# Adaptive-norm causal attention block followed by a top-4 routed expert layer

A Trainium2 kernel in Tile, and a series of changes to it. Each change is traced through the code, then its result is given.

The kernel handles 16 blocks of 512 tokens in two parts. In the attention part, `opening` and the `prologue` generators write rotated queries, keys and values to the DRAM tiles `qd`, `kd` and `vd`, `load` brings them back unit by unit, and `finish` and `send` route each finished block of the first phase into the expert rows `xs`; the `send` of a second-phase block is pulled in the expert part. In the expert part, each step loads two expert tiles, `inner_a`, `inner_b` and `give` compute them and scatter results to `yd`, and `back` adds the shared expert and combines the blocks of the first phase. PE, Activation, DVE and Pool instructions keep the order of the code under `manual_schedule`, while generators held in `Background` queues are pulled in between to fill gaps. Reads and writes of tiles, DRAM tiles included, are ordered by tracked dependencies, save between scatters declared independent of one another, and each pool tag limits how many of its tiles live at once.

## The inputs

The reference program's inputs, by name, type and shape:

~~~text
L0_attn_x: float32 [4, 2048, 256]
L0_attn_qkv_w: float32 [256, 768]
L0_attn_qkv_b: float32 [768]
L0_attn_out_w: float32 [256, 256]
L0_attn_out_b: float32 [256]
L0_ffn_gate_w: float32 [16, 256]
L0_ffn_gate_bias: float32 [16]
L0_ffn_w1: float32 [16, 192, 256]
L0_ffn_w2: float32 [16, 256, 192]
L0_ffn_w3: float32 [16, 192, 256]
L0_ffn_ws1: float32 [192, 256]
L0_ffn_ws2: float32 [256, 192]
L0_ffn_ws3: float32 [192, 256]
L0_c: float32 [4, 256]
L0_wmod: float32 [256, 1536]
~~~

## The kernel

This version passes the check below. Parts that the changes do not touch are left out, as marked.

~~~python
from contextlib import ExitStack
import concourse.bass as bass
import concourse.tile as tile
from concourse import mybir
from concourse.masks import make_causal_mask, make_identity
from concourse._compat import with_exitstack
F32 = mybir.dt.float32
FR = mybir.dt.float32r
BF = mybir.dt.bfloat16
U32 = mybir.dt.uint32
I32 = mybir.dt.int32
AF = mybir.ActivationFunctionType
ALU = mybir.AluOpType
AX = mybir.AxisListType
P = 128
B, T, D = 4, 2048, 256
H, HD = 16, 16
NG = 4
BT = 512
HB = BT // 2
NQ = T // BT
NB = B * NQ
E, I = 16, 192
EW = 2 * 2 * I + 2 * D
N = B * T
TT = 256
TC = TT // P
PHASES = (range(NB - NQ), range(NB - NQ, NB))
ROW = D + 4 + 4 + 8
VG = 4 * (HD + 1) + 16
SCALE = HD**-0.5
EPS = 1e-5
NEG = -1e30
class Budget:
    def __init__(self):
        self.bank, self.vector, self.pool = 1, 0.0, 0.0
    def step(self, vector, pool):
        self.bank = 1
        self.vector = min(self.vector + vector, 2.0)
        self.pool = min(self.pool + pool, 2.5)
    def has(self, need):
        bank, vector, pool = need
        return bank <= self.bank and (not vector or self.vector > 0) and (not pool or self.pool > 0)
    def take(self, need):
        bank, vector, pool = need
        self.bank -= bank
        self.vector -= vector
        self.pool -= pool
class Background:
# ... lines 50 to 54 left out
    def add(self, gen):
        self.queue.append(gen)
        if len(self.queue) == 1:
            self.ready()
    def ready(self):
        if self.queue:
            self.need = next(self.queue[0])
    def pull(self, n=1):
        while n > 0 and self.queue:
            self.budget.take(self.need)
            n -= 1
            self.pulled += 1
            try:
                self.need = next(self.queue[0])
            except StopIteration:
                self.queue.pop(0)
                self.ready()
    def fill(self, n=99):
        while n > 0 and self.queue and self.budget.has(self.need):
            self.pull(1)
            n -= 1
    def drain(self):
        while self.queue:
            self.pull(1)
class Phase:
    def __init__(self, blocks):
        self.blocks = blocks
        self.tokens = len(blocks) * BT
        self.region = self.tokens + TT
        self.pairs = -(-((4 * self.tokens + E * (TT - 1)) // TT) // 2)
        self.usual = -(-(4 * self.tokens + E * TT // 2) // (2 * TT))
@with_exitstack
# ... lines 87 to 103 left out
):
    nc = tc.nc
    PSUM = bass.MemoryType.PSUM
    EN = mybir.EngineType
    const = ctx.enter_context(tc.tile_pool(name="const", bufs=1))
    dram = ctx.enter_context(tc.tile_pool(name="dram", bufs=1, space=bass.MemoryType.DRAM))
    ident = const.tile([P, P], F32, name="ident")
    make_identity(nc, ident)
    mhalf = const.tile([P, 4], F32, name="mhalf")
    nc.vector.memset(mhalf, -0.5)
    cT = const.tile([P, 2, B], F32, name="cT")
    nc.sync.dma_start(cT, c)
    gwT = const.tile([P, 2, E], F32, name="gwT")
    gbias = const.tile([P, E], F32, name="gbias")
    bef = const.tile([P, E, E], F32, name="bef")
    sml = const.tile([P, 2 + len(PHASES), E], F32, name="sml")
    befb = const.tile([P, E, E], BF, name="befb")
    iota, steps = (sml[:, k, :] for k in range(2))
    iota_p = const.tile([P, 1], F32, name="iota_p")
    nc.gpsimd.iota(iota_p, [[0, 1]], base=0, channel_multiplier=1, allow_small_or_imprecise_dtypes=True)
    earlier = const.tile([P, P], BF, name="earlier")
# ... lines 125 to 129 left out
    ones = const.tile([P, P], BF, name="ones")
# ... lines 131 to 133 left out
    for k, ph in enumerate(phases):
        ph.xs = dram.tile([E * ph.region, ROW], F32, name=f"xs{k}")
        ph.yd = dram.tile([4 * ph.tokens + 2 * ph.pairs * TT, D], F32, name=f"yd{k}")
        ph.first = sml[:, 2 + k, :]
        ph.run = const.tile([P, E], F32, name=f"run{k}")
        ph.name = str(k)
    aside = const.tile([P, 2, TC], F32, name="aside")
# ... lines 141 to 144 left out
    four = const.tile([P, 4], F32, name="four")
# ... lines 146 to 148 left out
    zeros = const.tile([P, ROW], F32, name="zeros")
    mod = const.tile([P, 4, B], F32, name="mod")
    rowd = dram.tile([B, 4 * D], F32, name="rowd")
    def later_constants():
        nc.sync.dma_start(gwT, gate_w)
        nc.sync.dma_start(gbias, gate_bias.partition_broadcast(P))
        nc.sync.dma_start(bef, before.partition_broadcast(P))
        nc.sync.dma_start(sml, small.partition_broadcast(P))
        nc.vector.tensor_copy(befb, bef)
        for ph in phases:
            nc.vector.tensor_copy(ph.run, ph.first)
    x1d = [dram.tile([P, 4 * D], F32, name=f"x1d{n}") for n in range(NB)]
    hTd = [dram.tile([P, 2 * BT], F32, name=f"hTd{n}") for n in range(NB)]
    rowx = const.tile([P, NB, 4, 4], U32, name="rowx")
    between = const.tile([1, 1], F32, name="between")
    def run(gen):
        while True:
            try:
                next(gen)
            except StopIteration as end_:
                return end_.value
    def normalise(xb, pools, xn, apart=1):
        mv = pools.tile([P, 4, 2], F32, tag="mv", name="mv")
        for t in range(4):
            yield 0, 0.6, 0
            st = pools.tile([P, 6], F32, tag="bst", name="bst")
            nc.vector.bn_stats(st, xb[:, t, :])
            nc.vector.bn_aggr(mv[:, t, :], st)
        yield 0, 0.2, 1.0
        rs = pools.tile([P, 4], F32, tag="rs", name="rs")
        nc.vector.tensor_scalar_add(rs, mv[:, :, 1], EPS)
        nc.gpsimd.tensor_tensor(rs, rs, mhalf, ALU.pow)
        for _ in range(apart):
            yield 0, 0, 0
        for t in range(4):
            if t % 2 == 0:
                yield 0, 0.9, 0
            nc.vector.tensor_scalar(
                xn[:, t, :], xb[:, t, :], mv[:, t, 0:1], rs[:, t : t + 1], ALU.subtract, ALU.mult
            )
        return xn
    def transposed(rows, to, pools, psum, tag, evict):
        hT = pools.tile([P, 2, BT], F32, tag=to, name=to, bufs=1)
        for k in range(2):
            if k:
                yield 1, 0, 0
            pt = psum.tile([P, BT], F32, tag=tag, name="pt")
# ... lines 196 to 201 left out
    def route(lg, tp, apart):
        sc = tp.tile([P, 4, E], F32, tag="sc", name="sc")
# ... lines 204 to 207 left out
        sb = tp.tile([P, 4, E], F32, tag="sb", name="sb")
# ... lines 209 to 211 left out
        prs = tp.tile([P, 16, 6], F32, tag="prs", name="prs", bufs=1)
# ... lines 213 to 215 left out
        gs = tp.tile([P, 4, 4], F32, tag="gs", name="gs")
        nc.vector.tensor_reduce(gs.rearrange("p t g -> p (t g)"), prs, AX.X, ALU.max)
        yield 0, 0.8, 0
        def ranks(v, k, allowed):
# ... lines 220 to 223 left out
            gt = tp.tile(full, BF, tag=f"gt{k}", name=f"gt{k}", bufs=1)
# ... lines 225 to 227 left out
            eq = tp.tile(full, BF, tag=f"eq{k}", name=f"eq{k}", bufs=1)
# ... lines 229 to 241 left out
            rk = tp.tile([P, 4, k], F32, tag=f"rk{k}", name=f"rk{k}")
# ... lines 243 to 245 left out
        am = tp.tile([P, 4, E], BF, tag="am", name="am")
# ... lines 247 to 256 left out
        ch = tp.tile([P, 4, E], F32, tag="ch", name="ch")
        nc.vector.scalar_tensor_tensor(ch, re, 4.0, am, ALU.is_lt, ALU.mult)
        w = tp.tile([P, 4, E], F32, tag="w", name="w")
        nc.vector.tensor_mul(w, ch, sc)
        den = tp.tile([P, 4], F32, tag="den", name="den")
# ... lines 262 to 269 left out
    def send(n, xp, tp, psum, tag, apart=1):
        def wait():
            for _ in range(apart):
                yield 0, 0, 0
        ph = phase_of[n]
        yield 0, 0, 0
        row = xp.tile([P, 4, ROW], F32, tag="xs", name="row")
        xb = row[:, :, :D]
        nc.sync.dma_start(xb, x1d[n].rearrange("p (t d) -> p t d", d=D))
        if modbs[1] != n // NQ:
            modbs[1] = n // NQ
            modb = tp.tile([P, 2, D], F32, tag="modb", name="modb", bufs=1)
# ... lines 282 to 296 left out
        def evict(to, pt, k):
            nc.scalar.copy(to, pt)
# ... lines 299 to 302 left out
        lg = psum.tile([P, 4, E], F32, tag=tag, name="lg")
# ... lines 304 to 314 left out
        chb = tp.tile([P, 4, E], BF, tag="chb", name="chb")
# ... lines 316 to 318 left out
        pk = psum.tile([P, 5, E], F32, tag=tag, name="pk")
# ... lines 320 to 334 left out
        pos = tp.tile([P, 4, E], F32, tag="pos", name="pos")
# ... lines 336 to 339 left out
        sel = tp.tile(full, F32, tag="sel", name="sel", bufs=1)
# ... lines 341 to 348 left out
        for of, to in (
            (pos.unsqueeze(2).to_broadcast(full), None),
            (w.unsqueeze(2).to_broadcast(full), row[:, :, D + 4 : D + 8]),
            (iotas, row[:, :, D : D + 4]),
        ):
            yield 0, 1.0, 0
            each = tp.tile(full, F32, tag="each", name="each", bufs=1)
            nc.vector.tensor_mul(each, sel, of)
            if to is None:
                got = tp.tile([P, 4, 4], F32, tag="got", name="got", bufs=1)
                nc.vector.tensor_reduce(got, each, AX.X, ALU.add)
                nc.vector.tensor_copy(rowx[:, n], got)
            else:
                nc.vector.tensor_reduce(to, each, AX.X, ALU.add)
        nc.vector.tensor_scalar_add(
            row[:, :, D + 8 :],
            four.unsqueeze(2).to_broadcast([P, 4, 8]),
            4.0 * (n - ph.blocks[0]) * BT,
        )
        yield 0, 0, 0
        for t in range(4):
            for j in range(4):
                yield 0, 0, 1.1
                s_ = nc.gpsimd.indirect_dma_start(
                    out=ph.xs[:, :],
                    out_offset=bass.IndirectOffsetOnAxis(ap=rowx[:, n, t, j : j + 1], axis=0),
                    in_=row[:, t, :],
                    in_offset=None,
                )
                group = "rows" + ph.name
# ... lines 379 to 381 left out
    tabs = ctx.enter_context(tc.tile_pool(name="tabs", bufs=1))
    beyond = tabs.tile([P, 1], F32, name="beyond")
    beyondi = tabs.tile([P, 1], I32, name="beyondi")
    def find_tiles(ph):
        pairs = ph.pairs
        def small_tile(name, shape):
            return tabs.tile(shape, F32, tag=name, name=name)
# ... lines 389 to 456 left out
        tabi = tabs.tile([P, 2, 3], I32, tag="tabi", name="tabi")
        nc.vector.tensor_copy(tabi, tab)
        tabd = dram.tile([pairs, 6], I32, name="tabd" + ph.name)
        nc.sync.dma_start(tabd, tabi[:pairs].rearrange("p c k -> p (c k)"))
        ph.table = tabs.tile([P, pairs, 2, 3], I32, name="table" + ph.name)
# ... lines 462 to 468 left out
        ph.whose = tabs.tile([P, pairs, 2], F32, name="whose" + ph.name)
        nc.vector.tensor_copy(ph.whose, ph.table[:, :, :, 2])
    qd = [dram.tile([2 * NG * P, BT], F32, name=f"qd{n}") for n in range(NB)]
    kd = [dram.tile([2 * NG * P, BT], F32, name=f"kd{n}") for n in range(NB)]
    vd = [dram.tile([P, NG, 4, VG], F32, name=f"vd{n}") for n in range(NB)]
    with ExitStack() as actx:
        acst = actx.enter_context(tc.tile_pool(name="acst", bufs=1))
        kvp = actx.enter_context(tc.tile_pool(name="kv", bufs=3))
        xp = actx.enter_context(tc.tile_pool(name="xa", bufs=1))
        tp = actx.enter_context(tc.tile_pool(name="ta", bufs=2))
        ep = actx.enter_context(tc.tile_pool(name="ea", bufs=4))
        psp = actx.enter_context(tc.tile_pool(name="ps", bufs=3, space=PSUM))
        pop = actx.enter_context(tc.tile_pool(name="po", bufs=1, space=PSUM))
        wps = actx.enter_context(tc.tile_pool(name="wps", bufs=1, space=PSUM))
        actx.enter_context(tc.manual_schedule(engines={EN.PE, EN.Activation, EN.DVE, EN.Pool}))
        idb = acst.tile([P, P], BF, name="idb")
        nc.vector.tensor_copy(idb, ident)
        mask = acst.tile([P, 4, P], BF, name="mask")
# ... lines 487 to 489 left out
        pick = acst.tile([P, P], BF, name="pick")
# ... lines 491 to 494 left out
        for n in range(2):
            t_ = acst.tile([P, 4, 4, 2 + NQ], F32, name=f"mparts{n}")
            nc.gpsimd.memset(t_, NEG)
            mparts.append(t_)
            t_ = acst.tile([P, 4, P], BF, name=f"mb{n}")
            nc.gpsimd.memset(t_, 0.0)
            mbs.append(t_)
        wqkv = acst.tile([P, 2, 3 * D], F32, name="wqkv")
        bqkv = acst.tile([P, 3 * D], F32, name="bqkv")
        rp = acst.tile([P, T // P, 2, 2, HD // 2], F32, name="rp")
        wo = acst.tile([P, 2, D], F32, name="wo")
        ob = acst.tile([P, D], F32, name="ob")
        def values(t_):
            vh = t_[:, :, :, : 4 * (HD + 1)].rearrange("p g t (h e) -> p g t h e", e=HD + 1)
            nc.gpsimd.memset(t_, 0.0)
            for g in range(NG):
                nc.gpsimd.memset(vh[:, g, :, :, 0:1], 1.0)
            return t_, vh
        va_new, vh = values(acst.tile([P, NG, 4, VG], F32, name="va"))
        def store(n, cols, high, low, queues):
            for c_ in range(4):
                to = (qd, kd)[c_ // 2][n].rearrange("(h part d) t -> part h d t", part=4, d=HD)
                to = to[:, 8 * (c_ % 2) : 8 * (c_ % 2) + 8]
                for part in range(4):
                    of = (high, low, *((high, low) if c_ < 2 else (low, high)))[part]
                    queues[part % 2].dma_start(to[part][:, :, cols], of[:, c_, :].bitcast(F32))
        FIRST = 2
        def opening():
            full = [P, 2 * H, 2, HD // 2]
            xbs = [xp.tile([P, 4, D], F32, tag=tag, name="xb") for tag in ("xp", "xf")]
            wm = kvp.tile([P, 2, 6 * D], F32, tag="kt", name="wm")
            wms = wmod.rearrange("(k p) n -> p k n", p=P)
            def fetch(n):
                nc.sync.dma_start(
                    xbs[n], x[n * BT : (n + 1) * BT, :].rearrange("(t p) d -> p t d", p=P)
                )
            nc.sync.dma_start(wm[:, :, : 2 * D], wms[:, :, : 2 * D])
# ... lines 532 to 535 left out
            for n in range(1, FIRST):
                fetch(n)
            nc.sync.dma_start(wm[:, :, 2 * D :], wms[:, :, 2 * D :])
            sg = acst.tile([P, 2, B], F32, name="sg")
            nc.scalar.activation(sg, cT, AF.Sigmoid)
            nc.vector.tensor_mul(sg, sg, cT)
            def modulation():
                pm = wps.tile([P, 4, B], F32, tag="w", name="pm")
                for m in range(4):
                    for k in range(2):
                        nc.tensor.matmul(
                            pm[:, m, :],
                            lhsT=wm[:, k, m * P : (m + 1) * P],
                            rhs=sg[:, k, :],
                            start=(k == 0),
                            stop=(k == 1),
                        )
                nc.vector.tensor_copy(mod, pm)
                nc.vector.tensor_scalar_add(mod[:, 2:4, :], mod[:, 2:4, :], 1.0)
            def gate(g):
                sign = tp.tile([B, D], F32, tag="garow", name="sign", bufs=1)
                nc.vector.tensor_scalar(sign, g, 0.0, 2.0, ALU.is_ge, ALU.mult)
                nc.vector.tensor_scalar_add(sign, sign, -1.0)
                mag = tp.tile([B, D], F32, tag="obg", name="mag", bufs=1)
# ... lines 560 to 563 left out
            def modulation_rows():
                rows = xp.tile([B, 4, D], F32, tag="xs", name="rows")
                for m in range(2):
                    pr = wps.tile([B, 2, D], F32, tag="w", name="pr")
                    for k in range(2):
                        nc.tensor.matmul(
                            pr.rearrange("b m d -> b (m d)"),
                            lhsT=sg[:, k, :],
                            rhs=wm[:, k, (2 + 2 * m) * D : (4 + 2 * m) * D],
                            start=(k == 0),
                            stop=(k == 1),
                        )
                    nc.vector.tensor_copy(rows[:, 2 * m : 2 * m + 2, :], pr)
                nc.vector.tensor_scalar_add(rows[:, 2, :], rows[:, 2, :], 1.0)
                gate(rows[:, 0, :])
                gate(rows[:, 3, :])
                nc.sync.dma_start(rowd, rows.rearrange("b m d -> b (m d)"))
            hTs, vs, hls, qks, rots = {}, {}, {}, {}, {}
            def turned(n):
                def evict(to, pt, k):
                    nc.scalar.activation(
                        to, pt, AF.Identity, bias=mod[:, k, 0:1], scale=mod[:, 2 + k, 0:1]
                    )
                hTs[n] = run(
                    transposed(xbs[n], ("hT", "hT2", "aT")[n % 3], tp, pop, "po", evict)
                )
            def project(i):
                n, t = divmod(i, 4)
                if t == 0:
                    if n % 3:
                        t_ = kvp.tile([P, T // P, VG], F32, tag="vg", name="v0")
                        vs[n] = values(t_.rearrange("p (g t) e -> p g t e", t=4))
                    else:
                        vs[n] = va_new, vh
                ps = psp.tile([P, 2, BT], F32, tag="s", name="first")
                for to, cols in ((ps[:, 0], slice(0, 2 * D)), (ps[:, 1, :D], slice(2 * D, 3 * D))):
                    for k in range(2):
                        nc.tensor.matmul(
                            to,
                            lhsT=hTs[n][:, k, t * P : (t + 1) * P],
                            rhs=wqkv[:, k, cols],
                            start=(k == 0),
                            stop=(k == 1),
                        )
                qk = ep.tile([P, 2, BT], F32, tag="e", name="qk0")
                nc.vector.tensor_add(qk[:, 0], ps[:, 0], bqkv[:, : 2 * D])
                nc.vector.tensor_add(
                    vs[n][1][:, :, t, :, 1:],
                    ps[:, 1, :D].rearrange("p (g h e) -> p g h e", g=NG, e=HD),
                    bqkv[:, 2 * D :].rearrange("p (g h e) -> p g h e", g=NG, e=HD),
                )
                qks[i] = qk
                if t == 3:
                    nc.sync.dma_start(vd[n], vs[n][0])
            def rotate(i):
                n, t = divmod(i, 4)
                qk = qks.pop(i)
                parts = qk[:, 0].rearrange("p (h e two) -> p h e two", e=HD // 2, two=2)
                prod = []
                for s, eng in enumerate((nc.gpsimd, nc.vector)):
                    r_ = tp.tile(full, F32, tag=f"r{s}", name=f"r{s}", bufs=1)
                    eng.tensor_tensor(
                        r_,
                        parts[:, :, :, s].unsqueeze(2).to_broadcast(full),
                        rp[:, 4 * n + t, s].unsqueeze(1).to_broadcast(full),
                        ALU.mult,
                    )
                    prod.append(r_.rearrange("p h a e -> p h (a e)"))
                xr = qk[:, 1].rearrange("p (h d) -> p h d", d=HD)
                nc.vector.tensor_add(xr, prod[0], prod[1])
                rots[i] = xr
            def split(i):
                n, t = divmod(i, 4)
                xr = rots.pop(i)
                if t == 0:
                    t_ = kvp.tile([P, 2, T], FR, tag="kt", name="hl")
                    hls[n] = t_.rearrange("p k (c t) -> p k c t", t=BT)
                pt = wps.tile([P, 4, P], F32, tag="w", name="ptq")
                for c_ in range(4):
                    nc.tensor.transpose(
                        pt[:, c_, :],
                        xr[:, 8 * c_ : 8 * c_ + 8, :].rearrange("p h d -> p (h d)"),
                        ident,
                    )
                high, low = hls[n][:, 0], hls[n][:, 1]
                cols = slice(t * P, (t + 1) * P)
                nc.scalar.copy(high[:, :, cols], pt)
                whole = tp.tile([P, 4, P], F32, tag="whole", name="whole", bufs=1)
                nc.scalar.copy(whole, pt)
                nc.gpsimd.tensor_tensor(
                    low[:, :, cols], whole, high[:, :, cols].bitcast(F32), ALU.subtract
                )
                if n == 0 and t % 2:
                    at = slice((t - 1) * P, (t + 1) * P)
                    store(n, at, high[:, :, at], low[:, :, at], (nc.sync, nc.sync))
                elif t == 3:
                    store(n, slice(0, BT), high, low, (nc.sync, nc.sync))
            run(normalise(xbs[0], tp, xbs[0]))
            modulation()
            turned(0)
            run(normalise(xbs[1], tp, xbs[1]))
            project(0)
            project(1)
            rotate(0)
            project(2)
            for i in range(4 * FIRST):
                n, t = divmod(i, 4)
                if i + 1 < 4 * FIRST:
                    rotate(i + 1)
                if t == 0 and n + 1 < FIRST:
                    turned(n + 1)
                if i + 3 < 4 * FIRST:
                    project(i + 3)
                split(i)
                if i == 3:
                    modulation_rows()
                yield i
        def prologue(n):
            b, qb = divmod(n, NQ)
            yield 0, 0, 0
            xb = xp.tile([P, 4, D], F32, tag="xp", name="xb")
            nc.sync.dma_start(xb, x[n * BT : (n + 1) * BT, :].rearrange("(t p) d -> p t d", p=P))
            for _ in range(3):
                yield 0, 0, 0
            xn = yield from normalise(xb, tp, xb)
            yield 1, 0, 0
            def evict(to, pt, k):
# ... lines 691 to 700 left out
            def high_low(t, pt):
                if t % 2 == 0:
                    parts_[0] = tuple(
                        tp.tile([P, 4, HB], FR, tag=name, name=name, bufs=1)
# ... lines 705 to 708 left out
                whole = tp.tile([P, 4, P], F32, tag="whole", name="whole", bufs=1)
                nc.scalar.copy(whole, pt)
                return cols, whole
            def lower(cols, whole, high, low):
                nc.gpsimd.tensor_tensor(
                    low[:, :, cols], whole, high[:, :, cols].bitcast(F32), ALU.subtract
                )
            def halved(half, high, low):
                store(n, slice(half * HB, (half + 1) * HB), high, low, (nc.sync, nc.sync))
            for t in range(4):
                lT = [hT[:, k, t * P : (t + 1) * P] for k in range(2)]
                yield 1, 0.7, 0
                pq = wps.tile([P, BT], F32, tag="w", name="pq")
# ... lines 722 to 725 left out
                qk = tp.tile([P, 2 * D], F32, tag="qk", name="qk", bufs=1)
# ... lines 727 to 733 left out
                pv = wps.tile([P, D], F32, tag="w", name="pv")
# ... lines 735 to 746 left out
                for s in range(2):
                    yield 0, 0, 1.3
                    r_ = tp.tile(full, F32, tag=f"r{s}", name=f"r{s}", bufs=1)
# ... lines 750 to 761 left out
                pt = wps.tile([P, 4, P], F32, tag="w", name="ptq")
# ... lines 763 to 776 left out
        PIECES = 48
# ... lines 778 to 782 left out
        def pairs(rows, g):
            return rows[2 * g * P : (2 * g + 2) * P, :].rearrange("(q p) t -> p q t", p=P)
        def load(u):
            qt = kvp.tile([P, 2, 2, BT], FR, tag="qt", name="qt")
            for k, (n, g) in enumerate(units[u]):
                nc.sync.dma_start(qt[:, k].bitcast(F32), pairs(qd[n], g))
                qts[n, g] = qt[:, k]
            b, qb = divmod(n, NQ)
            kt = kvp.tile([P, 2, T], FR, tag="kt", name="kt")
            va = kvp.tile([P, T // P, VG], F32, tag="vg", name="vg")
            for kb in range(qb + 1):
                m = b * NQ + kb
                nc.sync.dma_start(
                    kt[:, :, kb * BT : (kb + 1) * BT].bitcast(F32), pairs(kd[m], g)
                )
                nc.sync.dma_start(va[:, 4 * kb : 4 * kb + 4, :], vd[m][:, g])
            for n, g in units[u]:
                kts[n, g], vas[n, g] = kt, va
        mts, turns = {}, []
        def row_max(n, g):
# ... lines 803 to 807 left out
            for q in range(2):
# ... lines 809 to 819 left out
                def best(ps, to, width):
                    nc.vector.tensor_reduce(to, ps[:, :, :width], AX.X, ALU.max)
                mine = parts[:, 2 * q : 2 * q + 2]
                for kb in range(qb):
                    for t in range(4):
                        yield 0, 1.15, 0
                        ps = psp.tile([P, 2, BT], F32, tag="s", name="ps")
# ... lines 827 to 829 left out
                ps = psp.tile([P, 2, BT], F32, tag="s", name="ps")
# ... lines 831 to 847 left out
                for t in range(1, 4):
                    yield 0, 0.15 + 0.27 * t, 0
                    ps = psp.tile([P, 2, BT], F32, tag="s", name="ps")
# ... lines 851 to 853 left out
            negm = tp.tile([P, 2, 2, 4], F32, tag="negm", name="negm")
# ... lines 855 to 867 left out
        def max_rows(n, g, mb):
            yield 0, 0, 0
            yield 1, 0, 0
            pm = wps.tile([P, 2, BT], BF, tag="w", name="pmx")
            for t in range(4):
                nc.tensor.transpose(pm[:, 0, t * P : (t + 1) * P], mb[:, t, :], idb)
            mt = tp.tile([P, BT], BF, tag="mt", name="mt", bufs=3)
            nc.scalar.copy(mt, pm[:, 0, :])
            mts[n, g] = mt
        def max_pieces(unit):
            return sum(8 * (n % NQ + 1) + 1 for n, g in unit)
        atoks = {}
        def divided(n, g, osb):
            yield 0, 0, 0
            yield 1, 0.7, 0
            if g == 0:
                while len(atoks) > 1:
                    ends.pull(1)
                atoks[n] = tp.tile([P, 4, D], F32, tag="atok", name="atok")
            pt = wps.tile([P, 4, P], F32, tag="w", name="pot")
# ... lines 888 to 890 left out
            rl = tp.tile([P, 4, 4], F32, tag="rl", name="rl")
# ... lines 892 to 901 left out
        def finish(n):
            b = n // NQ
            yield 0, 0, 0
            if gates.get("batch") != b:
                gates["batch"] = b
                garow = tp.tile([P, D], F32, tag="garow", name="garow", bufs=1)
                nc.sync.dma_start(garow, rowd[b, :D].partition_broadcast(P))
                wog = tp.tile([P, 2, D], F32, tag="wog", name="wog", bufs=1)
# ... lines 910 to 912 left out
                obg = tp.tile([P, D], F32, tag="obg", name="obg", bufs=1)
# ... lines 914 to 916 left out
            xb = xp.tile([P, 4, D], F32, tag="xf", name="xb")
            nc.sync.dma_start(xb, x[n * BT : (n + 1) * BT, :].rearrange("(t p) d -> p t d", p=P))
            yield 1, 0, 0
            def evict(to, pt, k):
                nc.scalar.copy(to, pt)
# ... lines 922 to 929 left out
            for t2 in range(2):
                yield 1, 0.7, 0
                ps = wps.tile([P, 2, D], F32, tag="w", name="pj")
                for t in range(2):
                    at = (2 * t2 + t) * P
                    for k in range(2):
                        nc.tensor.matmul(
                            ps[:, t, :],
                            lhsT=aT[:, k, at : at + P],
                            rhs=wog[:, k, :],
                            start=(k == 0),
                            stop=(k == 1),
                        )
                nc.vector.tensor_add(xb[:, halves[t2]], xb[:, halves[t2]], ps)
            nc.sync.dma_start(x1d[n], xb.rearrange("p t d -> p (t d)"))
            if phase_of[n] is phases[0]:
                after.add(send(n, xp, tp, wps, "w"))
                finished.append(n)
                if len(finished) == len(phases[0].blocks):
                    after.add(find_tiles(phases[0]))
        budget = Budget()
        ahead, maxes, after_max, over, ends, after = (Background(budget) for _ in range(6))
        for i in opening():
            if i == 3:
                load(0)
                load(1)
        maxes.add(row_max(*units[0][0]))
        maxes.drain()
        after_max.drain()
        later_constants()
# ... lines 960 to 963 left out
        def heads():
            for ph in phases:
                for e in range(E):
                    yield 0, 0, 0
                    yield 0, 0, 0
                    yield 0, 0, 0.1
                    nc.gpsimd.memset(zeros[:, 0:1], 0.0)
                    nc.sync.dma_start(
                        ph.xs[e * ph.region : e * ph.region + TT, :].rearrange(
                            "(p t) d -> p t d", p=P
                        ),
                        zeros.unsqueeze(1).to_broadcast([P, TC, ROW]),
                    )
        after.add(heads())
        for n in range(FIRST, NQ):
            ahead.add(prologue(n))
        for n in range(NQ, NB, NQ):
            for k in (1, 2, 0, 3):
                ahead.add(prologue(n + k))
        need, starts = [], [0]
        order = [n for n in range(FIRST, NQ)]
        order += [n + k for n in range(NQ, NB, NQ) for k in (1, 2, 0, 3)]
        for u, unit in enumerate(units):
            b, qb = divmod(unit[-1][0], NQ)
            blocks = [b * NQ + k for k in range(qb + 1)]
            need.append(max([order.index(n) + 1 for n in blocks if n in order] + [0]))
            starts.append(starts[-1] + sum(4 * (n % NQ + 1) for n, g in unit))
        marks = [(0, 0)]
        for u in range(len(units)):
            step = starts[u - 1] - (starts[u - 1] - starts[u - 2]) // 3 if u > 1 else 0
            if need[u] > marks[-1][1]:
                marks.append((step, need[u]))
        def due(at):
            for (a0, v0), (a1, v1) in zip(marks, marks[1:]):
                if at <= a1:
                    return int(-(-PIECES * (v0 + (v1 - v0) * (at - a0) / (a1 - a0)) // 1))
            return PIECES * marks[-1][1]
        def weigh(step):
            n, g, k_, nkt, off, es, va = step
            if k_ == 0:
                pos_[0] = pop.tile([P, BT], F32, tag="po", name="po")
# ... lines 1005 to 1013 left out
            if k_ == nkt - 1:
                over.drain()
                osb = tp.tile([P, BT], F32, tag="osb", name="osb", bufs=1)
# ... lines 1017 to 1021 left out
        for u, unit in enumerate(units):
# ... lines 1023 to 1041 left out
            for s_, (n, g, k_, nkt, off) in enumerate(steps_):
# ... lines 1043 to 1049 left out
                es = [ep.tile([P, 2, BT], F32, tag="e", name="e") for q in range(2)]
                sts = [psp.tile([P, 2, BT], F32, tag="s", name="st") for q in range(2)]
# ... lines 1052 to 1101 left out
    wp = ctx.enter_context(tc.tile_pool(name="wexp", bufs=4))
    xp = ctx.enter_context(tc.tile_pool(name="xm", bufs=2))
    tp = ctx.enter_context(tc.tile_pool(name="tm", bufs=2))
    hp = ctx.enter_context(tc.tile_pool(name="hm", bufs=3))
    lp = ctx.enter_context(tc.tile_pool(name="late", bufs=1))
    banks = ctx.enter_context(tc.tile_pool(name="banks", bufs=8, space=PSUM))
    ctx.enter_context(tc.manual_schedule(engines={EN.PE, EN.Activation, EN.DVE, EN.Pool}))
    wsh = hp.tile([P, EW], F32, name="wsh", bufs=1)
    nc.sync.dma_start(wsh, w_all[E])
    gbs = hp.tile([P, B, D], F32, name="gbs", bufs=1)
    for b in range(B):
        nc.sync.dma_start(gbs[:, b, :], rowd[b, 3 * D :].partition_broadcast(P))
    def bank(name, shape=(P, 2 * TT)):
        return banks.tile(list(shape), F32, tag="b", name=name)
# ... lines 1116 to 1119 left out
    issued = []
    def entry(ph, i, c_, k, high):
        with ExitStack() as s_:
            if issued:
                s_.enter_context(tc.issue_after(issued[-1].ins))
            return nc.sync.value_load(
                ph.table[0:1, i, c_, k : k + 1], min_val=0, max_val=high
            )
    def load(m):
        ph, i = pairs[m]
        wt = wp.tile([P, 2, EW], F32, tag="wt", name="wt")
        xt = xp.tile([P, 2, TC, ROW], F32, tag="xt", name="xt", bufs=5)
        for c_ in range(2):
            e = entry(ph, i, c_, 0, E - 1)
            nc.sync.dma_start(wt[:, c_, :], w_all[bass.ds(e, 1), :, :].rearrange("o p n -> (o p) n"))
            r = entry(ph, i, c_, 1, E * ph.region - TT)
            d_ = nc.sync.dma_start(
                xt[:, c_].rearrange("p t d -> p (t d)"),
                ph.xs[bass.ds(r, TT), :].rearrange("(p t) d -> p (t d)", p=P),
            )
            issued.append(d_)
        wts_[m], xts[m] = wt, xt
    def turn(m, other=lambda: None):
        xt = xts[m].rearrange("p c t r -> p (c t) r")
        xT = tp.tile([P, 2, 2 * TT], F32, tag="xT", name="xT")
        for k in range(2):
            pt = bank("ptx")
            for t in range(2 * TC):
                nc.tensor.transpose(
                    pt[:, t * P : (t + 1) * P], xt[:, t, k * P : (k + 1) * P], ident
                )
            if k:
                nc.vector.tensor_copy(xT[:, k, :], pt)
            else:
                nc.scalar.copy(xT[:, k, :], pt)
                other()
        xTs[m] = xT
    def gate_up(wt, xT, cols):
        ps = bank("gu")
        for k in range(2):
            for c_ in range(2):
                nc.tensor.matmul(
                    ps[:, c_ * TT : (c_ + 1) * TT],
                    lhsT=wt[:, c_, k * 2 * I + cols : k * 2 * I + cols + P],
                    rhs=xT[:, k, c_ * TT : (c_ + 1) * TT],
                    start=(k == 0 and c_ == 0),
                    stop=(k == 1),
                    skip_group_check=True,
                )
        return ps
    def silu_mul(to, g, u):
        nc.scalar.activation(to, g, AF.Sigmoid)
        nc.vector.tensor_mul(to, to, g)
        nc.vector.tensor_mul(to, to, u)
    def inner_a(wt, xT, other=lambda: None):
        g = gate_up(wt, xT, 0)
        other()
        u = gate_up(wt, xT, P)
        ha = hp.tile([P, 2 * TT], F32, tag="ha", name="ha")
        silu_mul(ha, g, u)
        return ha
    def inner_b(wt, xT):
        gu = gate_up(wt, xT, 2 * P)
        hb = hp.tile([P, TT], F32, tag="hb", name="hb")
        for half in range(2):
            cols = slice(half * TT, (half + 1) * TT)
            silu_mul(hb[64 * half : 64 * half + 64, :], gu[:64, cols], gu[64:, cols])
        return hb
    def outer(wt, ha, hb):
        pss = [bank(f"y{half}", (P, 2, D)) for half in range(2)]
        for half in range(2):
            for t in range(2):
                at_ = (2 * half + t) * P
                nc.tensor.matmul(
                    pss[half][:, t, :],
                    lhsT=ha[:, at_ : at_ + P],
                    rhs=wt[:, half, 4 * I : 4 * I + D],
                    start=(t == 0),
                    stop=False,
# ... lines 1199 to 1212 left out
    def give(m, ha, hb):
        ph, i = pairs[m]
        xt = xts.pop(m)
        full = [P, 2, TC, 4]
        here = tp.tile(full, F32, tag="here", name="here")
        nc.vector.tensor_tensor(
            here,
            xt[:, :, :, D : D + 4],
            ph.whose[:, i, :].unsqueeze(2).unsqueeze(3).to_broadcast(full),
            ALU.is_equal,
        )
        picked = []
        for k, of in enumerate(
            (
                xt[:, :, :, D + 4 : D + 8],
                iota[:, 1:5].unsqueeze(1).unsqueeze(2).to_broadcast(full),
            )
        ):
            each = tp.tile(full, F32, tag=f"is{k}", name=f"is{k}")
            nc.vector.tensor_mul(each, here, of)
            got = tp.tile([P, 2, TC], F32, tag=f"of{k}", name=f"of{k}")
            nc.vector.tensor_reduce(got, each, AX.X, ALU.add)
            picked.append(got)
        w, slot = picked
        off = float(4 * ph.tokens + 2 * i * TT)
        to = tp.tile([P, 2, TC], U32, tag="to", name="to")
        there = tp.tile([P, 2, TC], F32, tag="there", name="there")
        nc.vector.tensor_add(there, slot, xt[:, :, :, D + 8])
        nc.vector.scalar_tensor_tensor(
            there, there, off, aside, ALU.subtract, ALU.subtract
        )
        nc.vector.scalar_tensor_tensor(there, slot, 0.0, there, ALU.is_gt, ALU.mult)
        nc.vector.scalar_tensor_tensor(to, there, off, aside, ALU.add, ALU.add)
        w, to = w.rearrange("p c t -> p (c t)"), to.rearrange("p c t -> p (c t)")
        yt = hp.tile([P, 2 * TC, D], F32, tag="yt", name="yt")
        pss = outer(wts_.pop(m), ha, hb)
        for t in range(2 * TC):
            ps = pss[t // 2][:, t % 2, :]
            if t < 2:
                nc.scalar.activation(yt[:, t, :], ps, AF.Copy, scale=w[:, t : t + 1])
            else:
                nc.vector.tensor_scalar(yt[:, t, :], ps, w[:, t : t + 1], None, ALU.mult)
        for t in range(2 * TC):
            s_ = nc.gpsimd.indirect_dma_start(
                out=ph.yd[:, :],
                out_offset=bass.IndirectOffsetOnAxis(ap=to[:, t : t + 1], axis=0),
                in_=yt[:, t, :],
                in_offset=None,
            )
            group = "results" + ph.name
            tc.declare_no_dep(s_.ins, group=group, reason="rows are distinct")
            tc.add_to_no_dep_group(group, s_.ins)
            nc.gpsimd.memset(between, 0.0)
    bases, results = {}, {}
    def fetch(n):
        hT = xp.tile([P, 2, BT], F32, tag="hTs", name="hTs")
        nc.sync.dma_start(hT.rearrange("p k t -> p (k t)"), hTd[n])
        base = xp.tile([P, 4, D], F32, tag="base", name="base", bufs=5)
        nc.sync.dma_start(base.rearrange("p t d -> p (t d)"), x1d[n])
        bases[n] = base
        return hT
    def collect(n):
        ph = phase_of[n]
        at = 4 * (n - ph.blocks[0]) * BT
        yg = xp.tile([P, 4, 4, D], F32, tag="yg", name="yg")
        nc.sync.dma_start(
            yg.rearrange("p t j d -> p t (j d)"),
            ph.yd[at : at + 4 * BT, :].rearrange("(t p j) d -> p t (j d)", p=P, j=4),
        )
        results[n] = yg
    def shared(n, hT):
        def up(cols):
            ps = bank("sgu")
            for k in range(2):
# ... lines 1287 to 1292 left out
                )
            return ps
        yield 0, 0, 0
        g, u = up(0), up(P)
        ha = hp.tile([P, BT], F32, tag="sha", name="sha", bufs=1)
# ... lines 1298 to 1303 left out
        hb = hp.tile([P, HB], F32, tag="shb", name="shb", bufs=1)
# ... lines 1305 to 1320 left out
        y = hp.tile([P, 4, D], F32, tag="sy", name="sy", bufs=1)
# ... lines 1322 to 1327 left out
        nc.gpsimd.tensor_tensor(bases[n], bases[n], y, ALU.add)
    def combine(n):
        yg, base = results.pop(n), bases.pop(n)
        for t in (slice(0, 2), slice(2, 4)):
            yield 0, 0, 0
            nc.vector.tensor_add(yg[:, t, :2], yg[:, t, :2], yg[:, t, 2:])
        nc.gpsimd.tensor_tensor(yg[:, :, 0], yg[:, :, 0], yg[:, :, 1], ALU.add)
        yield 0, 0, 0
        nc.vector.tensor_mul(
            yg[:, :, 0], yg[:, :, 0], gbs[:, n // NQ, :].unsqueeze(1).to_broadcast([P, 4, D])
        )
        nc.gpsimd.tensor_tensor(yg[:, :, 0], yg[:, :, 0], base, ALU.add)
        nc.sync.dma_start(
            out[n * BT : (n + 1) * BT, :].rearrange("(t p) d -> p t d", p=P), yg[:, :, 0]
        )
    def back():
        yield 0, 0, 0
        hT = fetch(0)
        collect(0)
        for n in range(NB):
            now, hT = hT, None
            if n + 1 < NB:
                yield 0, 0, 0
                hT = fetch(n + 1)
                if n + 1 in phases[0].blocks:
                    collect(n + 1)
            yield from shared(n, now)
            if n in phases[0].blocks:
                yield from combine(n)
    budget = Budget()
    late, rest = Background(budget), Background(budget)
    for n in phases[1].blocks:
        late.add(send(n, lp, lp, banks, "b", 3))
    late.add(find_tiles(phases[1]))
    for m in range(3):
        load(m)
    held = None
    turn(0)
    for m in range(end + 1):
        def other():
            if m < split:
                late.pull(1)
            else:
                rest.pull(2)
        if m == split + 1:
            rest.add(back())
        if m < end:
            ha = inner_a(wts_[m], xTs[m], other)
            other()
            if m + 1 < end:
                turn(m + 1, other)
        other()
        if held is not None:
            give(*held)
            other()
        if m < end:
            if m + 3 == split:
                late.drain()
            if m + 3 < end:
                load(m + 3)
            hb = inner_b(wts_[m], xTs.pop(m))
            held = (m, ha, hb)
        other()
        if m < split:
            other()
    rest.drain()
    more_tiles = nc.values_load(beyondi[0:1, 0:1], min_val=0, max_val=E)
    halves = [(n, half) for n in phases[1].blocks for half in range(2)]
    def collect_half(n, half):
        at = 4 * ((n - phases[1].blocks[0]) * BT + half * HB)
        yg = wp.tile([P, 2, 4, D], F32, tag="wt", name="yh")
        nc.sync.dma_start(
            yg.rearrange("p t j d -> p t (j d)"),
            phases[1].yd[at : at + 4 * HB, :].rearrange("(t p j) d -> p t (j d)", p=P, j=4),
        )
        return yg
    ygs = {k: collect_half(*k) for k in halves[:4]}
    for i, (n, half) in enumerate(halves):
        yg, y = ygs.pop((n, half)), bases[n][:, 2 * half : 2 * half + 2]
        nc.vector.tensor_add(yg[:, :, :2], yg[:, :, :2], yg[:, :, 2:])
        nc.vector.tensor_add(yg[:, :, 0], yg[:, :, 0], yg[:, :, 1])
        nc.vector.tensor_mul(
            yg[:, :, 0], yg[:, :, 0], gbs[:, n // NQ, :].unsqueeze(1).to_broadcast([P, 2, D])
        )
        nc.vector.tensor_add(y, y, yg[:, :, 0])
        at = n * BT + half * HB
        nc.scalar.dma_start(out[at : at + HB, :].rearrange("(t p) d -> p t d", p=P), y)
        if i + 4 < len(halves):
            ygs[halves[i + 4]] = collect_half(*halves[i + 4])
    with tc.If(more_tiles > 0):
        issued.clear()
        for m in range(end, len(pairs)):
            load(m)
            turn(m)
            ha = inner_a(wts_[m], xTs[m])
            hb = inner_b(wts_[m], xTs.pop(m))
            give(m, ha, hb)
        for n in range(NB):
            hT = fetch(n)
            collect(n)
            for gen in (shared(n, hT), combine(n)):
                for _ in gen:
                    pass
def _rope():
# ... lines 1432 to 1434 left out
    )
    freqs = np.arange(T, dtype=np.float32)[:, None] * inv[None, :]
    both = np.concatenate([np.sin(freqs), np.cos(freqs)], axis=-1)
    sin, cos = both[:, ::2], both[:, 1::2]
    tab = np.stack([np.stack([cos, sin], 1), np.stack([-sin, cos], 1)], 1)
    return np.ascontiguousarray(tab.reshape(T // P, P, 2, 2, HD // 2).transpose(1, 0, 2, 3, 4))
def kernel(**inputs):
# ... lines 1442 to 1445 left out
    def rows_on_partitions(a):
        return a.reshape(-1, P, a.shape[-1]).transpose(1, 0, 2)
# ... lines 1448 to 1476 left out
    args = [
        nc.dram_tensor(k, a.shape, mybir.dt.from_np(a.dtype), kind="ExternalInput").ap()
        for k, a in arrays.items()
    ]
    args.append(nc.dram_tensor("out", (B * T, D), F32, kind="ExternalOutput").ap())
# ... lines 1482 to 1486 left out
~~~

## The check

Each version is built for the chip and then run in the instruction-level simulator with its race detector on. The run must end, and the outputs must be finite and agree with the reference within bounds. A version can fail by a data race (a PSUM bank conflict among them), a semaphore race, a deadlock, NaN or inf, wrong values, a read of memory that it has not written, or a refusal by the build. The simulator fills memory that was never written with NaN and refuses most reads of bytes that still belong to an earlier tile. Tile gives a tile its slot at its first write; tiles of one tag take their slots in the order in which the code first writes them, while other ready work may be reordered; a deadlock over slots is found when the kernel is built.

## Change 1, to the kernel above

~~~diff
--- before.py
+++ after.py
@@ -25,7 +25,7 @@
 N = B * T
 TT = 256
 TC = TT // P
-PHASES = (range(NB - NQ), range(NB - NQ, NB))
+PHASES = ([n for n in range(NB) if n not in (NB - NQ, NB - 1)], [NB - NQ, NB - 1])
 ROW = D + 4 + 4 + 8
 VG = 4 * (HD + 1) + 16
 SCALE = HD**-0.5
@@ -363,7 +363,7 @@
         nc.vector.tensor_scalar_add(
             row[:, :, D + 8 :],
             four.unsqueeze(2).to_broadcast([P, 4, 8]),
-            4.0 * (n - ph.blocks[0]) * BT,
+            4.0 * ph.blocks.index(n) * BT,
         )
         yield 0, 0, 0
         for t in range(4):
@@ -1273,7 +1273,7 @@
         return hT
     def collect(n):
         ph = phase_of[n]
-        at = 4 * (n - ph.blocks[0]) * BT
+        at = 4 * ph.blocks.index(n) * BT
         yg = xp.tile([P, 4, 4, D], F32, tag="yg", name="yg")
         nc.sync.dma_start(
             yg.rearrange("p t j d -> p t (j d)"),
@@ -1368,7 +1368,7 @@
             if m < split:
                 late.pull(1)
             else:
-                rest.pull(2)
+                rest.pull(4)
         if m == split + 1:
             rest.add(back())
         if m < end:
@@ -1394,7 +1394,7 @@
     more_tiles = nc.values_load(beyondi[0:1, 0:1], min_val=0, max_val=E)
     halves = [(n, half) for n in phases[1].blocks for half in range(2)]
     def collect_half(n, half):
-        at = 4 * ((n - phases[1].blocks[0]) * BT + half * HB)
+        at = 4 * (phases[1].blocks.index(n) * BT + half * HB)
         yg = wp.tile([P, 2, 4, D], F32, tag="wt", name="yh")
         nc.sync.dma_start(
             yg.rearrange("p t j d -> p t (j d)"),
~~~

This change splits the blocks into two non-contiguous phases, takes row offsets from `blocks.index(n)`, and doubles the pulls from `rest`. Two things are to be checked: whether the offsets that `send` writes into `row` agree with the rows of `yd` that `collect` and `collect_half` read, and whether each late `send` uses a `modb` tile written from `lp`, given the batch kept in `modbs[1]`.

For block 13 the index is 12, so `send` writes `4.0 * 12 * BT`, and `collect` starts at the same row, 24,576. For block 15 the index is 1, and `send` and `collect_half` both start at 2,048. The offsets agree.

Phase 0 now holds blocks 13 and 14 of batch 3, the last batch, so `modbs[1]` is 3 when attention ends. The late `send(12)` and `send(15)` compare 3 with 3 and make no `modb` in `lp`. They are left with the tile of pool `ta`, closed with `actx`. A tile is released only after all its accessors, so its bytes stay held until those late reads. `wexp`, `xm`, `tm` and `hm` alone need about 167 KiB of the 208 the Trainium skill's SBUF page gives, so later tiles lie over them.

Such a tile, written earlier in the code, waits for the release; the release waits for the late reads; the reads stand behind that write on engines kept in code order. `give(0)` never reaches `outer`, `wt` of steps 0 to 3 keeps all four slots, and `load(4)` waits forever.

Verdict: it deadlocks.

Result: the version deadlocked.

~~~text
DeadlockException: Deadlock detected!
Tile wt_26660 (needed by I-26671, InstDMACopy from kernel.py::1134) is waiting for a slot of tag 'wt' (without tag= or offset=, a tile's tag is its name) of pool 'wexp' (bufs=4); all of that tag's slots are held by wt_26348, wt_26390, wt_26432, wt_26516.
Tile hTs_34739 (needed by I-34740, InstDMACopy from kernel.py::1269) is waiting for a slot of tag 'hTs' (without tag= or offset=, a tile's tag is its name) of pool 'xm' (bufs=2); all of that tag's slots are held by hTs_34665, hTs_34671.
Tile base_35129 (needed by I-35130, InstDMACopy from kernel.py::1271) is waiting for a slot of tag 'base' (without tag= or offset=, a tile's tag is its name) of pool 'xm' (bufs=5); all of that tag's slots are held by base_34667, base_34673, base_34741, base_34902, base_35008.
[cut]
~~~

## Change 2, to the kernel above

~~~diff
--- before.py
+++ after.py
@@ -25,7 +25,7 @@
 N = B * T
 TT = 256
 TC = TT // P
-PHASES = (range(NB - NQ), range(NB - NQ, NB))
+PHASES = ([n for n in range(NB) if n not in (NB - NQ, NB - 1)], [NB - NQ, NB - 1])
 ROW = D + 4 + 4 + 8
 VG = 4 * (HD + 1) + 16
 SCALE = HD**-0.5
@@ -82,7 +82,8 @@
         self.tokens = len(blocks) * BT
         self.region = self.tokens + TT
         self.pairs = -(-((4 * self.tokens + E * (TT - 1)) // TT) // 2)
-        self.usual = -(-(4 * self.tokens + E * TT // 2) // (2 * TT))
+        padding = TT // 2 if self.tokens > E * TT else 3 * TT // 4
+        self.usual = -(-(4 * self.tokens + E * padding) // (2 * TT))
 @with_exitstack
 def adaln_attention_moe(
     ctx: ExitStack,
@@ -363,7 +364,7 @@
         nc.vector.tensor_scalar_add(
             row[:, :, D + 8 :],
             four.unsqueeze(2).to_broadcast([P, 4, 8]),
-            4.0 * (n - ph.blocks[0]) * BT,
+            4.0 * ph.blocks.index(n) * BT,
         )
         yield 0, 0, 0
         for t in range(4):
@@ -522,6 +523,7 @@
         def opening():
             full = [P, 2 * H, 2, HD // 2]
             xbs = [xp.tile([P, 4, D], F32, tag=tag, name="xb") for tag in ("xp", "xf")]
+            xbs += [tp.tile([P, 4, D], F32, tag="atok", name="xb") for _ in range(2)]
             wm = kvp.tile([P, 2, 6 * D], F32, tag="kt", name="wm")
             wms = wmod.rearrange("(k p) n -> p k n", p=P)
             def fetch(n):
@@ -533,7 +535,7 @@
             nc.sync.dma_start(wqkv, qkv_w.rearrange("(k p) n -> p k n", p=P))
             nc.sync.dma_start(bqkv, qkv_b.partition_broadcast(P))
             nc.sync.dma_start(rp, rope)
-            for n in range(1, FIRST):
+            for n in range(1, NQ):
                 fetch(n)
             nc.sync.dma_start(wm[:, :, 2 * D :], wms[:, :, 2 * D :])
             sg = acst.tile([P, 2, B], F32, name="sg")
@@ -1273,7 +1275,7 @@
         return hT
     def collect(n):
         ph = phase_of[n]
-        at = 4 * (n - ph.blocks[0]) * BT
+        at = 4 * ph.blocks.index(n) * BT
         yg = xp.tile([P, 4, 4, D], F32, tag="yg", name="yg")
         nc.sync.dma_start(
             yg.rearrange("p t j d -> p t (j d)"),
@@ -1356,6 +1358,7 @@
                 yield from combine(n)
     budget = Budget()
     late, rest = Background(budget), Background(budget)
+    modbs[1] = None
     for n in phases[1].blocks:
         late.add(send(n, lp, lp, banks, "b", 3))
     late.add(find_tiles(phases[1]))
@@ -1368,7 +1371,7 @@
             if m < split:
                 late.pull(1)
             else:
-                rest.pull(2)
+                rest.pull(4)
         if m == split + 1:
             rest.add(back())
         if m < end:
@@ -1394,7 +1397,7 @@
     more_tiles = nc.values_load(beyondi[0:1, 0:1], min_val=0, max_val=E)
     halves = [(n, half) for n in phases[1].blocks for half in range(2)]
     def collect_half(n, half):
-        at = 4 * ((n - phases[1].blocks[0]) * BT + half * HB)
+        at = 4 * (phases[1].blocks.index(n) * BT + half * HB)
         yg = wp.tile([P, 2, 4, D], F32, tag="wt", name="yh")
         nc.sync.dma_start(
             yg.rearrange("p t j d -> p t (j d)"),
~~~

This change makes the phases non-contiguous, indexes blocks by position, resets `modbs[1]`, alters `usual`, raises the pulls from `rest`, and fetches all `NQ` first-batch blocks in `opening`. Two things are to be checked: whether the two extra `xbs` tiles free their `atok` slots before `divided` needs them, and whether every late `send` reads a `modb` written from `lp` for its batch.

Tag `atok` of pool `ta` has two slots, and `fetch(2)` and `fetch(3)` fill both by DMA. `opening` still runs `range(4 * FIRST)`, eight steps, and only `xbs[0]` and `xbs[1]` are normalised and turned; `prologue(2)` and `prologue(3)` load `x` again into tag `xp`. Each extra tile has one accessor, its own DMA from an input, and is released when that DMA ends. The tiles of `divided` come third and later in first-write order and find the slots free.

`modbs[1] = None` stands before the late sends are added, and `add` runs a send at most to its first `yield 0, 0, 0`, ahead of the test. `send(12)` compares `None` with 3, makes `modb` in `lp` and stores 3. `send(15)` finds 15 // 4 equal to 3 and keeps that tile, whose pool is still open. One tile meets `bufs=1`.

Block 13 gives row 24,576 in both `send` and `collect`. In phase 1, `usual` becomes 7,168 / 512 = 14, within its 16 pairs; phase 0 has 60 by either formula.

Verdict: it passes the check.

Result: the version passed the check.

## Change 3, on top of change 2

~~~diff
--- before.py
+++ after.py
@@ -523,7 +523,6 @@
         def opening():
             full = [P, 2 * H, 2, HD // 2]
             xbs = [xp.tile([P, 4, D], F32, tag=tag, name="xb") for tag in ("xp", "xf")]
-            xbs += [tp.tile([P, 4, D], F32, tag="atok", name="xb") for _ in range(2)]
             wm = kvp.tile([P, 2, 6 * D], F32, tag="kt", name="wm")
             wms = wmod.rearrange("(k p) n -> p k n", p=P)
             def fetch(n):
@@ -535,7 +534,7 @@
             nc.sync.dma_start(wqkv, qkv_w.rearrange("(k p) n -> p k n", p=P))
             nc.sync.dma_start(bqkv, qkv_b.partition_broadcast(P))
             nc.sync.dma_start(rp, rope)
-            for n in range(1, NQ):
+            for n in range(1, FIRST):
                 fetch(n)
             nc.sync.dma_start(wm[:, :, 2 * D :], wms[:, :, 2 * D :])
             sg = acst.tile([P, 2, B], F32, name="sg")
@@ -1275,7 +1274,7 @@
         return hT
     def collect(n):
         ph = phase_of[n]
-        at = 4 * ph.blocks.index(n) * BT
+        at = 4 * (n - ph.blocks[0]) * BT
         yg = xp.tile([P, 4, 4, D], F32, tag="yg", name="yg")
         nc.sync.dma_start(
             yg.rearrange("p t j d -> p t (j d)"),
@@ -1358,7 +1357,6 @@
                 yield from combine(n)
     budget = Budget()
     late, rest = Background(budget), Background(budget)
-    modbs[1] = None
     for n in phases[1].blocks:
         late.add(send(n, lp, lp, banks, "b", 3))
     late.add(find_tiles(phases[1]))
~~~

This change removes the extra `xbs` tiles and fetches, removes the reset of `modbs[1]`, and computes the offset in `collect` from `n - ph.blocks[0]`. Two things are to be checked: whether the first late `send` reads a `modb` tile that was written from `lp`, and whether `collect` reads the rows of `yd` that `send` assigned to each block of a non-contiguous phase.

Phase 0 contains blocks 13 and 14 of batch 3, the last batch, so the attention part leaves 3 in `modbs[1]`. With the reset gone, `send(12)` tests `modbs[1] != n // NQ`, compares 3 with 3, and makes no tile in `lp`. The only `modb` left is that of pool `ta`, closed with `actx`. Its release waits for all accessors, now including the late sends.

The later pools reuse that space. A tile on those bytes, written ahead of the late reads, waits for the release; the release waits for the reads; the reads stand behind that write, because the four compute engines keep code order. `give(0)` therefore never reaches `outer(wts_.pop(m), ha, hb)`. Tag `wt` has four slots, held by steps 0 to 3, and the fifth tile, for `load(4)`, gets none.

`collect` holds a second fault. For block 13 `send` uses index 12, row 24,576, while `collect` reads from 26,624, the rows of block 14. That would give wrong values, but the deadlock is met first, when the kernel is built.

Verdict: it deadlocks.

Result: the version deadlocked.

~~~text
DeadlockException: Deadlock detected!
Tile wt_26660 (needed by I-26671, InstDMACopy from kernel.py::1135) is waiting for a slot of tag 'wt' (without tag= or offset=, a tile's tag is its name) of pool 'wexp' (bufs=4); all of that tag's slots are held by wt_26348, wt_26390, wt_26432, wt_26516.
Tile hTs_34739 (needed by I-34740, InstDMACopy from kernel.py::1270) is waiting for a slot of tag 'hTs' (without tag= or offset=, a tile's tag is its name) of pool 'xm' (bufs=2); all of that tag's slots are held by hTs_34665, hTs_34671.
Tile base_35129 (needed by I-35130, InstDMACopy from kernel.py::1272) is waiting for a slot of tag 'base' (without tag= or offset=, a tile's tag is its name) of pool 'xm' (bufs=5); all of that tag's slots are held by base_34667, base_34673, base_34741, base_34902, base_35008.
[cut]
~~~

## Change 4, to the kernel above

~~~diff
--- before.py
+++ after.py
@@ -1152,7 +1152,6 @@
                 nc.vector.tensor_copy(xT[:, k, :], pt)
             else:
                 nc.scalar.copy(xT[:, k, :], pt)
-                other()
         xTs[m] = xT
     def gate_up(wt, xT, cols):
         ps = bank("gu")
@@ -1171,10 +1170,8 @@
         nc.scalar.activation(to, g, AF.Sigmoid)
         nc.vector.tensor_mul(to, to, g)
         nc.vector.tensor_mul(to, to, u)
-    def inner_a(wt, xT, other=lambda: None):
-        g = gate_up(wt, xT, 0)
-        other()
-        u = gate_up(wt, xT, P)
+    def inner_a(wt, xT):
+        g, u = gate_up(wt, xT, 0), gate_up(wt, xT, P)
         ha = hp.tile([P, 2 * TT], F32, tag="ha", name="ha")
         silu_mul(ha, g, u)
         return ha
@@ -1364,22 +1361,21 @@
     held = None
     turn(0)
     for m in range(end + 1):
-        def other():
+        def other(k):
             if m < split:
-                late.pull(1)
+                late.pull((3, 2, 2)[k])
             else:
-                rest.pull(2)
+                rest.pull((5, 3, 4)[k])
         if m == split + 1:
             rest.add(back())
         if m < end:
-            ha = inner_a(wts_[m], xTs[m], other)
-            other()
+            ha = inner_a(wts_[m], xTs[m])
+            other(0)
             if m + 1 < end:
-                turn(m + 1, other)
-        other()
+                turn(m + 1)
+        other(1)
         if held is not None:
             give(*held)
-            other()
         if m < end:
             if m + 3 == split:
                 late.drain()
@@ -1387,33 +1383,16 @@
                 load(m + 3)
             hb = inner_b(wts_[m], xTs.pop(m))
             held = (m, ha, hb)
-        other()
-        if m < split:
-            other()
+        other(2)
     rest.drain()
     more_tiles = nc.values_load(beyondi[0:1, 0:1], min_val=0, max_val=E)
-    halves = [(n, half) for n in phases[1].blocks for half in range(2)]
-    def collect_half(n, half):
-        at = 4 * ((n - phases[1].blocks[0]) * BT + half * HB)
-        yg = wp.tile([P, 2, 4, D], F32, tag="wt", name="yh")
-        nc.sync.dma_start(
-            yg.rearrange("p t j d -> p t (j d)"),
-            phases[1].yd[at : at + 4 * HB, :].rearrange("(t p j) d -> p t (j d)", p=P, j=4),
-        )
-        return yg
-    ygs = {k: collect_half(*k) for k in halves[:4]}
-    for i, (n, half) in enumerate(halves):
-        yg, y = ygs.pop((n, half)), bases[n][:, 2 * half : 2 * half + 2]
-        nc.vector.tensor_add(yg[:, :, :2], yg[:, :, :2], yg[:, :, 2:])
-        nc.vector.tensor_add(yg[:, :, 0], yg[:, :, 0], yg[:, :, 1])
-        nc.vector.tensor_mul(
-            yg[:, :, 0], yg[:, :, 0], gbs[:, n // NQ, :].unsqueeze(1).to_broadcast([P, 2, D])
-        )
-        nc.vector.tensor_add(y, y, yg[:, :, 0])
-        at = n * BT + half * HB
-        nc.scalar.dma_start(out[at : at + HB, :].rearrange("(t p) d -> p t d", p=P), y)
-        if i + 4 < len(halves):
-            ygs[halves[i + 4]] = collect_half(*halves[i + 4])
+    for n in phases[1].blocks[:2]:
+        collect(n)
+    for n in phases[1].blocks:
+        for _ in combine(n):
+            pass
+        if n + 2 in phases[1].blocks:
+            collect(n + 2)
     with tc.If(more_tiles > 0):
         issued.clear()
         for m in range(end, len(pairs)):
~~~

This change groups the background pulls into three calls of `other(k)` per step and finishes the second phase with `collect` and `combine` instead of half blocks. Two things are to be checked: whether the `yg` slots suffice for the tiles kept in `results` at the end, and whether `late` still finishes the second phase's `xs` rows and `table` before `load` reads them.

Tag `yg` in `xm` has two slots. `rest.drain()` completes `back`, whose `combine` has popped every entry of `results` for blocks 0 to 11. The tail then collects blocks 12 and 13, filling both slots. `combine(12)` pops its tile and ends with the DMA to `out`; only then does the code reach `collect(14)`, which waits for that DMA and takes the slot. `collect(15)` follows `combine(13)` in the same way. At most two entries are live. The four `base` tiles that `combine` pops fit in five slots, and `give` for the last step runs at `m == end`, before any of these reads of `yd`.

While `m < split`, the three calls pull 3 + 2 + 2 = 7 pieces of `late` per step. The order of writers and loads does not depend on that rate: once `late.drain()` has run at `m + 3 == split`, the four sends and then `find_tiles(phases[1])` have been emitted. The next statement that loads is `load(m + 3)`, so `xs` and `table` have their writers earlier in the code, and tracked dependencies order the reads behind them.

Verdict: it passes the check.

Result: the version passed the check.

## Change 5, on top of change 4

~~~diff
--- before.py
+++ after.py
@@ -363,7 +363,7 @@
         nc.vector.tensor_scalar_add(
             row[:, :, D + 8 :],
             four.unsqueeze(2).to_broadcast([P, 4, 8]),
-            4.0 * (n - ph.blocks[0]) * BT,
+            4.0 * ph.blocks.index(n) * BT,
         )
         yield 0, 0, 0
         for t in range(4):
@@ -522,6 +522,7 @@
         def opening():
             full = [P, 2 * H, 2, HD // 2]
             xbs = [xp.tile([P, 4, D], F32, tag=tag, name="xb") for tag in ("xp", "xf")]
+            xbs += [tp.tile([P, 4, D], F32, tag="atok", name="xb") for _ in range(2)]
             wm = kvp.tile([P, 2, 6 * D], F32, tag="kt", name="wm")
             wms = wmod.rearrange("(k p) n -> p k n", p=P)
             def fetch(n):
@@ -533,7 +534,7 @@
             nc.sync.dma_start(wqkv, qkv_w.rearrange("(k p) n -> p k n", p=P))
             nc.sync.dma_start(bqkv, qkv_b.partition_broadcast(P))
             nc.sync.dma_start(rp, rope)
-            for n in range(1, FIRST):
+            for n in range(1, NQ):
                 fetch(n)
             nc.sync.dma_start(wm[:, :, 2 * D :], wms[:, :, 2 * D :])
             sg = acst.tile([P, 2, B], F32, name="sg")
@@ -653,11 +654,8 @@
                 nc.gpsimd.tensor_tensor(
                     low[:, :, cols], whole, high[:, :, cols].bitcast(F32), ALU.subtract
                 )
-                if n == 0 and t % 2:
-                    at = slice((t - 1) * P, (t + 1) * P)
-                    store(n, at, high[:, :, at], low[:, :, at], (nc.sync, nc.sync))
-                elif t == 3:
-                    store(n, slice(0, BT), high, low, (nc.sync, nc.sync))
+                if t == 3:
+                    store(n, slice(0, BT), high, low, (nc.sync, nc.scalar))
             run(normalise(xbs[0], tp, xbs[0]))
             modulation()
             turned(0)
@@ -666,16 +664,18 @@
             project(1)
             rotate(0)
             project(2)
-            for i in range(4 * FIRST):
+            for i in range(4 * NQ):
                 n, t = divmod(i, 4)
-                if i + 1 < 4 * FIRST:
+                if i + 1 < 4 * NQ:
                     rotate(i + 1)
-                if t == 0 and n + 1 < FIRST:
+                if t == 0 and n + 1 < NQ:
                     turned(n + 1)
-                if i + 3 < 4 * FIRST:
+                if i + 3 < 4 * NQ:
                     project(i + 3)
                 split(i)
-                if i == 3:
+                if t == 1 and n + 2 < NQ:
+                    run(normalise(xbs[n + 2], tp, xbs[n + 2]))
+                if i == 6:
                     modulation_rows()
                 yield i
         def prologue(n):
@@ -950,10 +950,12 @@
         budget = Budget()
         ahead, maxes, after_max, over, ends, after = (Background(budget) for _ in range(6))
         for i in opening():
-            if i == 3:
+            if i == 4 * NQ - 6:
                 load(0)
                 load(1)
-        maxes.add(row_max(*units[0][0]))
+                maxes.add(row_max(*units[0][0]))
+            if i >= 4 * NQ - 2:
+                maxes.pull(2)
         maxes.drain()
         after_max.drain()
         later_constants()
@@ -975,14 +977,11 @@
                         zeros.unsqueeze(1).to_broadcast([P, TC, ROW]),
                     )
         after.add(heads())
-        for n in range(FIRST, NQ):
-            ahead.add(prologue(n))
         for n in range(NQ, NB, NQ):
             for k in (1, 2, 0, 3):
                 ahead.add(prologue(n + k))
         need, starts = [], [0]
-        order = [n for n in range(FIRST, NQ)]
-        order += [n + k for n in range(NQ, NB, NQ) for k in (1, 2, 0, 3)]
+        order = [n + k for n in range(NQ, NB, NQ) for k in (1, 2, 0, 3)]
         for u, unit in enumerate(units):
             b, qb = divmod(unit[-1][0], NQ)
             blocks = [b * NQ + k for k in range(qb + 1)]
@@ -1139,7 +1138,7 @@
             )
             issued.append(d_)
         wts_[m], xts[m] = wt, xt
-    def turn(m, other=lambda: None):
+    def turn(m):
         xt = xts[m].rearrange("p c t r -> p (c t) r")
         xT = tp.tile([P, 2, 2 * TT], F32, tag="xT", name="xT")
         for k in range(2):
~~~

This change has `opening` process all `NQ` first-batch blocks, moves `load(0)` and `load(1)` later in the loop over it and `row_max` into that loop, and drops the matching prologues. Two things are to be checked: whether `wm`, the `hl` tiles and the loaded `kt` tiles can share the three `kt` slots in first-write order, and whether those loads read only parts of `qd`, `kd` and `vd` already stored.

Tag `kt` has three slots. In first-write order come `wm`, `hl` of block 0 at `split(0)`, of block 1 at `split(4)`, of block 2 at `split(8)`, two `kt` tiles of the loads after `i == 10`, and `hl` of block 3 at `split(12)`. `wm` is last read by `modulation_rows` at `i == 6`, and blocks 0 and 1 are stored in `split(3)` and `split(7)`. Those three slots thus go to block 2 and the two loads. Block 2 is stored in `split(11)`, so its slot serves block 3 while both loaded tiles stay live.

In the version it starts from, both loads stand at `i == 3`, where only block 0 is stored, so block 0 is all they name. At `i == 10` its `store` and the `vd[0]` DMA of `project(3)` are earlier in the code. Later loads follow `split(15)`, which stores block 3.

`normalise` of `xbs[2]` and `xbs[3]` at steps 1 and 5 precedes `turned(2)` and `turned(3)` at steps 4 and 8. `order` and `ahead` both hold twelve blocks.

Verdict: it passes the check.

Result: the version passed the check.

## Change 6, on top of change 2

~~~diff
--- before.py
+++ after.py
@@ -25,7 +25,7 @@
 N = B * T
 TT = 256
 TC = TT // P
-PHASES = ([n for n in range(NB) if n not in (NB - NQ, NB - 1)], [NB - NQ, NB - 1])
+PHASES = (range(NB - NQ), range(NB - NQ, NB))
 ROW = D + 4 + 4 + 8
 VG = 4 * (HD + 1) + 16
 SCALE = HD**-0.5
@@ -82,8 +82,7 @@
         self.tokens = len(blocks) * BT
         self.region = self.tokens + TT
         self.pairs = -(-((4 * self.tokens + E * (TT - 1)) // TT) // 2)
-        padding = TT // 2 if self.tokens > E * TT else 3 * TT // 4
-        self.usual = -(-(4 * self.tokens + E * padding) // (2 * TT))
+        self.usual = -(-(4 * self.tokens + E * TT // 2) // (2 * TT))
 @with_exitstack
 def adaln_attention_moe(
     ctx: ExitStack,
@@ -523,7 +522,6 @@
         def opening():
             full = [P, 2 * H, 2, HD // 2]
             xbs = [xp.tile([P, 4, D], F32, tag=tag, name="xb") for tag in ("xp", "xf")]
-            xbs += [tp.tile([P, 4, D], F32, tag="atok", name="xb") for _ in range(2)]
             wm = kvp.tile([P, 2, 6 * D], F32, tag="kt", name="wm")
             wms = wmod.rearrange("(k p) n -> p k n", p=P)
             def fetch(n):
@@ -535,7 +533,7 @@
             nc.sync.dma_start(wqkv, qkv_w.rearrange("(k p) n -> p k n", p=P))
             nc.sync.dma_start(bqkv, qkv_b.partition_broadcast(P))
             nc.sync.dma_start(rp, rope)
-            for n in range(1, NQ):
+            for n in range(1, FIRST):
                 fetch(n)
             nc.sync.dma_start(wm[:, :, 2 * D :], wms[:, :, 2 * D :])
             sg = acst.tile([P, 2, B], F32, name="sg")
~~~

This change restores the contiguous phases, the earlier `usual` and the shorter fetch in `opening`, keeping `blocks.index(n)`, the `modbs[1]` reset and `rest.pull(4)`. Two things are to be checked: whether the five `base` buffers hold every entry of `bases` alive while `back` runs, and whether `banks` has slots for what four pieces of `rest` write between the two `gate_up` calls of `inner_a`.

`back` fetches `base` for block `n + 1` before `shared(n)`, and `combine(n)` pops it for blocks 0 to 11. Up to `n == 11` two entries are alive, `n` and `n + 1`. Blocks 12 to 15 are not combined in `back`, so at `n == 14` the entries are 12, 13, 14 and 15. Four is the most, against `bufs=5`, and every older tile has its last reader earlier in the code.

Tag `b` has eight slots of `(P, 2 * TT)` fp32, 2 KiB each, one bank by the Trainium skill's PSUM page. Between its two `gate_up` calls, `inner_a` holds one bank, `g`. `fetch`, `collect` and `combine` write none. One `shared` needs three banks for 384 columns at 128 each, and two for a `[P, 4, D]` result, five in all. Its result is in the SBUF tile `y` before the closing GpSimd add, so the next `shared` starts with those banks read. Five, plus `g`, plus the `u` that follows make seven of eight, so no write waits for a reader behind it.

Verdict: it passes the check.

Result: the version passed the check.
